# A change to a kernel

A Trainium2 kernel in raw Bass. Each change is traced through the code before it is run; then its result is given, and at the end why.

## The inputs

From the reference program:

~~~python
kernel_name = 'mk_adj_preln_d2_adj_r2_09c14d'
_drawn_inputs = setup_inputs
def setup_inputs(seed: int=0):
    np.random.seed(seed)
    _w = jnp.asarray
    def _rec_inputs():
        import jax
        import jax.numpy as jnp
        _gk = jax.random.key(seed)
        x = -9.806e-05 + 1 * jax.random.normal(jax.random.fold_in(_gk, 1), (4096, 128), jnp.float32)
        _w = (1.0 + jnp.arange(4096, dtype=jnp.float32)) ** (-0.5)
        _w = _w / _w.mean()
        _pij = jnp.clip(0.00195312 * _w[:, None] * _w[None, :], 0.0, 1.0)
        _a = jax.random.uniform(jax.random.fold_in(_gk, 2), (4096, 4096)) < _pij
        _a = jnp.logical_or(_a, jnp.eye(4096, dtype=bool))
        _af = _a.astype(jnp.float32)
        _af = _af * jax.random.uniform(jax.random.fold_in(_gk, 3), (4096, 4096), jnp.float32, 0.05, 1)
        adj = _af
        return (x, adj)
    x, adj = _rec_inputs()
    def _L0_gnn_setup():
        import jax, jax.numpy as jnp
        import numpy as np
        def _lap_mul(A, x):
            d = 1.0 / jnp.sqrt(jnp.sum(A, axis=-1))
            return d[:, None] * (A @ (d[:, None] * x))
        key = jax.random.key(seed)
        k1, k2, k3, k4, k5, k6 = jax.random.split(key, 6)
        N, D_IN, D_OUT = (2048, 128, 128)
        x = jax.random.normal(k1, (N, D_IN), dtype=jnp.float32)
        A = jax.random.uniform(k2, (N, N), dtype=jnp.float32)
        s1 = 1.0 / np.sqrt(D_IN)
        W1 = jax.random.uniform(k3, (D_IN, D_OUT), minval=-s1, maxval=s1, dtype=jnp.float32)
        b1 = jax.random.uniform(k4, (D_OUT,), minval=-s1, maxval=s1, dtype=jnp.float32)
        W2 = jax.random.uniform(k5, (D_IN, D_OUT), minval=-s1, maxval=s1, dtype=jnp.float32)
        b2 = jax.random.uniform(k6, (D_OUT,), minval=-s1, maxval=s1, dtype=jnp.float32)
        return {'x': x, 'A': A, 'W1': W1, 'b1': b1, 'W2': W2, 'b2': b2, 'sigma': 1, 'k': 4}
    _L0_gnn_all = _L0_gnn_setup()
    _L0_gnn_in = {k: v for k, v in _L0_gnn_all.items() if k in ('W1', 'b1', 'W2', 'b2')}
    del _L0_gnn_all
    def _L1_gnn_setup():
        import jax, jax.numpy as jnp
        import numpy as np
        N, IN_F, OUT_F = (4096, 128, 128)
        key = jax.random.key(seed)
        k1, k2, k3 = jax.random.split(key, 3)
        x = jax.random.normal(k1, (N, IN_F), dtype=jnp.float32)
        adj = jax.random.uniform(k2, (N, N), dtype=jnp.float32)
        limit = np.sqrt(6.0 / (IN_F + OUT_F)).astype(np.float32)
        weight = jax.random.uniform(k3, (IN_F, OUT_F), dtype=jnp.float32, minval=-limit, maxval=limit)
        return {'x': x, 'adj': adj, 'weight': weight}
    _L1_gnn_all = _L1_gnn_setup()
    _L1_gnn_in = {k: v for k, v in _L1_gnn_all.items() if k in ('weight',)}
    del _L1_gnn_all
    return {'x': x, 'adj': adj, 'L0_gnn_W1': _L0_gnn_in['W1'], 'L0_gnn_b1': _L0_gnn_in['b1'], 'L0_gnn_W2': _L0_gnn_in['W2'], 'L0_gnn_b2': _L0_gnn_in['b2'], 'L1_gnn_weight': _L1_gnn_in['weight']}
def setup_inputs(seed=0):
    import zlib
    import numpy as np
    out = dict(_drawn_inputs(seed))
    spreads = {}
    factors = {}
    for name, (base, spread) in spreads.items():
        noise = np.random.default_rng([zlib.crc32(name.encode()), seed]).standard_normal(out[name].shape)
        drawn = base * np.exp(spread * noise) if base else spread * noise
        out[name] = jnp.asarray(drawn.astype(out[name].dtype))
    for name, factor in factors.items():
        out[name] = (out[name] * factor).astype(out[name].dtype)
    return out
~~~

## The kernel

This version passes the check below. Parts that the changes do not touch are left out, as marked.

~~~python
from contextlib import ExitStack
import concourse.bass as bass
from concourse import mybir
F32 = mybir.dt.float32
F32R = mybir.dt.float32r
BF16 = mybir.dt.bfloat16
U32 = mybir.dt.uint32
ALU = mybir.AluOpType
ACT = mybir.ActivationFunctionType
AX_X = mybir.AxisListType.X
ds = bass.ds
P = 128
N = 4096
D = 128
CH = 512
NC = N // CH
SUB = CH // P
NR = N // P
HALF = SUB // 2 * CH
K = 4
EPS = 1e-5
SLOPE = 0.1
SLOTS = 13
RING = NC
SCH = 2
GRP = 8
KEPT = 2
DROPPED = {(r, J) for J in range(NC) for r in range(J) if J - r > KEPT}
PARTS = 4
ROWS_FIRST = True
DEPTH_A = 3
DEPTH_D = 4
def first_reads(R):
    return list(range(R)) + list(range(R, NC)) if ROWS_FIRST else list(range(R, NC)) + list(range(R))
Z = dict(u=2, rows=2, make=3, turn=3, squares=4, hi=5, lo=5)
NEG = dict(parts=5, spread=6, copy=7)
Z_TURNS = NC + 7
def stage(R):
    if R == NC:
        return [(None, [r]) for r in range(NC)]
    early = max(R - 1, 0)
    turns = [(J, list(range(i * early // NC, (i + 1) * early // NC))) for i, J in enumerate(first_reads(R))]
    return turns + ([(None, [R - 1])] if R else [])
def plan_phase_a():
    rows = [(R, J) for R in range(NC) for J in first_reads(R) if J < R]
    cols = [(r, J) for J in range(NC) for r in range(J + 1)]
    freed = {}
    for R in range(NC + 1):
        for i, (_, rs) in enumerate(stage(R)):
            freed.update({(r, R - 1): (R, i) for r in rs})
    loads, sums = [], 0
    for R in range(NC):
        order = [(R, J, True) for J in first_reads(R)]
        order += [(r, R, False) for r in range(R) if (r, R) in DROPPED]
        for i, (r, J, first) in enumerate(order):
            sums += first
            ld = dict(r=r, J=J, reduced=sums if first else 0, row=0, col=0)
            if first and (r, J) in DROPPED:
                ld["key"] = (R, i)
            elif J < r:
                ld["row"] = rows.index((r, J)) + 1
                ld["key"] = (R, i + 1)
            else:
                ld["col"] = cols.index((r, J)) + 1
                ld["key"] = freed[r, J]
            loads.append(ld)
    owner, count = [None] * SLOTS, [0] * SLOTS
    for ld in loads:
        s = min(range(SLOTS), key=lambda i: (-1,) if owner[i] is None else owner[i]["key"])
        ld["slot"], ld["before"] = s, owner[s]
        owner[s] = ld
        count[s] += 1
        ld["landed"] = 16 * count[s]
    return loads
def adds(n):
    R, J = divmod(n, NC)
    return (NC - 1) * R + (J if J == 1 else max(J - 1, 0))
LOADS = plan_phase_a()
SUMMED = [ld for ld in LOADS if ld["reduced"]]
ROWBLK = {(ld["r"], ld["J"]): ld for ld in LOADS if ld["row"]}
COLBLK = {(ld["r"], ld["J"]): ld for ld in LOADS if ld["col"]}
N_ROW, N_COL = len(ROWBLK), len(COLBLK)
A_HALVES = 2 * N_COL
C_CHUNKS = NC - SCH
C_HALVES = 2 * NC * C_CHUNKS
TURNS = [("C", c, J) for c in range(SCH, NC) for J in range(NC)]
TURNS += [("D", 0, J) for J in range(NC - 1)] + [("D", 1, J) for J in range(3)] + [("D", 0, NC - 1)]
TURNS += [("D", 1, J) for J in range(3, NC)]
HOLD = TURNS.index(("D", 0, NC - 1))
STAGE = {c: dict(add=8 * c + 12, v=8 * c + 14, w2=8 * c + 14, x1=8 * c + 16, x3=8 * c + 20, lo=8 * c + 21)
         for c in range(4)}
STAGE[4] = dict(add=40, v=42, w2=42, x1=44, x3=47, lo=48)
STAGE[5] = dict(add=44, v=46, w2=46, x1=48, x3=50, lo=51)
STAGE[6] = dict(add=49, v=51, w2=51, x1=52, x3=53, lo=54)
STAGE[7] = dict(add=55, v=56, w2=56, x1=57, x3=58, lo=58)
LN_BEFORE = [(3, 0), (4, 1), (5, 2), (7, 0), (7, 2)] + [None] * 3
WEIGH = {(c, q): 8 * c + 4 + 2 * q for c in range(4) for q in range(SUB)}
WEIGH.update({(4 + i // SUB, i % SUB): g for i, g in enumerate(
    (36, 37, 38, 39, 40, 41, 42, 43, 45, 46, 47, 48, 51, 52, 53, 54))})
def due(stage, g):
    return [c for c in range(NC) if STAGE[c][stage] == g]
def weighs(g, hf):
    ops = []
    for (c, q), at in WEIGH.items():
        if c < 4:
            ops += [(c, q, 1 + 2 * (g - at) + hf)] if at <= g <= at + 1 and 2 * (g - at) + hf < K - 1 else []
        elif g == at:
            ops += [(c, q, k) for k in ((1,) if hf == 0 else (2, 3))]
    return ops
def build(nc, x, at, w1, b1, w2, b2, w3, out):
    with ExitStack() as ctx:
        def sb(name, shape, dt=F32, stack=ctx):
            return stack.enter_context(nc.sbuf_tensor(name, shape, dt))
        def sem(name):
            return ctx.enter_context(nc.semaphore(name))
        h = sb("h", [P, NR, D])
        ut = sb("ut", [P, 2, CH])
        zt = sb("zt", [P, 2, SUB, D])
        negsq = sb("negsq", [P, N], BF16)
        x2s = sb("x2s", [P, GRP, D])
        with ExitStack() as c:
            near_odd = sb("near_odd", [P, SUB, D], F32, c)
        zslot = sb("zslot", [P, 2, 2, P], F32R)
        w1s, w2s, w3s = (sb(n, [D, D]) for n in ("w1s", "w2s", "w3s"))
        b1s, b2s = sb("b1s", [P, D]), sb("b2s", [P, D])
        ident = sb("ident", [P, P])
        ident16 = sb("ident16", [P, P], BF16)
        ones16 = sb("ones16", [P, P], BF16)
        ones = sb("ones", [P, 1])
        neghalf = sb("neghalf", [P, NR])
        poshalf = sb("poshalf", [P, K])
        stats = sb("stats", [P, NR, 6])
        meanvar = sb("meanvar", [P, NR, 2])
        vareps = sb("vareps", [P, NR])
        rstd = sb("rstd", [P, NR])
        negmean = sb("negmean", [P, NR])
        shift = sb("shift", [P, NR])
        deg = sb("deg", [P, NR])
        dis = sb("dis", [P, NR])
        sq = sb("sq", [P, NR])
        sqv = sb("sqv", [P, 3, NR])
        sqp = sb("sqp", [P, 3, NR], BF16)
        dis2 = sb("dis2", [P, NR])
        putby = sb("putby", [P, SUB])
        s4 = sb("s4", [P, NR, K])
        idx = sb("idx", [P, NR, K], U32)
        top = sb("top", [P, GRP, 8])
        topi = sb("topi", [P, GRP, 8], U32)
        dist = sb("dist", [P, GRP, 4, K])
# ... lines 150 to 155 left out
        with ExitStack() as a:
# ... lines 157 to 159 left out
            split_a = sb("split_a", [P, DEPTH_A, 2, HALF], F32R, a)
            blk = sb("blk", [P, SLOTS, SUB, CH], F32, a)
        with ExitStack() as g:
            even = []
# ... lines 164 to 169 left out
        with ExitStack() as s:
            score = sb("score", [P, 2, N], F32, s)
        split_d = sb("split_d", [P, DEPTH_D, 2, HALF], F32R)
        odd = negsq[:, :].bitcast(F32).rearrange("p (q k f) -> p q k f", q=SUB, k=K)
        near = [[x2s[:, SUB + q, :] for q in range(SUB)],
                [near_odd[:, q, :] for q in range(SUB)]]
        def xg(c, q, k):
            return odd[:, q, k, :] if c % 2 else even[q % 2][:, q // 2, k, :]
        ps = ctx.enter_context(nc.psum_tensor("ps", [P, NC, CH], F32))
        x2d = nc.dram_tensor("x2_rows", (N, D), F32, kind="Internal").ap()
        x_in, w_in, b_in, xb_in = (sem(n) for n in ("x_in", "w_in", "b_in", "xb_in"))
        blk_in = [sem(f"blk_in{i}") for i in range(SLOTS)]
        ring_in = [sem(f"ring_in{i}") for i in range(RING)]
        consts, ident_z, ident_ok = sem("consts"), sem("ident_z"), sem("ident_ok")
# ... lines 184 to 189 left out
        zt_mm, zhi_ok, zlo_ok, sqv_ok, sqp_mm, negsq_ok = (
            sem(n) for n in ("zt_mm", "zhi_ok", "zlo_ok", "sqv_ok", "sqp_mm", "negsq_ok"))
        zslot_ok, zz_mm, score_ok, top_ok, topi_ok = (
            sem(n) for n in ("zslot_ok", "zz_mm", "score_ok", "top_ok", "topi_ok"))
        dist_ok, s4_ok, deg2_ok, dis2_ok, x2_ok, x2hi_ok, x2lo_ok, x2_used, idx_ok = (
            sem(n) for n in ("dist_ok", "s4_ok", "deg2_ok", "dis2_ok", "x2_ok", "x2hi_ok", "x2lo_ok",
                             "x2_used", "idx_ok"))
        x2_out = [sem("x2_out0"), sem("x2_out1")]
# ... lines 198 to 205 left out
        def static(v):
            return isinstance(v, int)
        def wait_apart(eng, signal, value):
            eng.wait_ge(signal, value)
            eng.sem_inc(waited)
        block = ctx.enter_context(nc.Block())
        @block.sync
        def _(sp):
            sp.dma_start(xp[:, :, :], x[:, :, :]).then_inc(x_in, 16)
            for n, ld in enumerate(LOADS):
                old = ld["before"]
                if n == 2:
                    for dst, src in ((w1s, w1), (w2s, w2), (w3s, w3)):
                        sp.dma_start(dst[:, :], src[:, :]).then_inc(w_in, 16)
                    for dst, src in ((b1s, b1), (b2s, b2)):
                        sp.dma_start(dst[:, :], src.rearrange("(a f) -> a f", a=1).broadcast_to([P, D])).then_inc(b_in, 16)
                if old is not None:
# ... lines 223 to 226 left out
                    if old["col"]:
                        sp.wait_ge(lo_made, 2 * old["col"])
                sp.dma_start(blk[:, ld["slot"], :, :], at[ld["r"], ld["J"]]).then_inc(blk_in[ld["slot"]], 16)
            sp.wait_ge(lo_made, A_HALVES)
            sp.wait_ge(split_used, A_HALVES)
            def load_s(J, half):
                for c in range(SCH):
                    slot = SUB + 2 * half + c
                    sp.dma_start(ring[:, slot, :, :], at[c, J]).then_inc(ring_in[slot], 16)
            load_s(0, 0)
            load_s(1, 1)
            for J in range(SUB):
                sp.dma_start(ring[:, J, :, :], at[SCH, J]).then_inc(ring_in[J], 16)
            with sp.Fori(0, NC // 2 - 1) as it:
                for half in range(2):
                    sp.wait_ge(x2_used, it * GRP + SUB * (half + 1))
                    for c in range(SCH):
                        slot = SUB + 2 * half + c
                        sp.dma_start(ring[:, slot, :, :], at[c, ds(it * 2 + (2 + half), 1)].rearrange(
                            "a p s c -> (a p) s c")).then_inc(ring_in[slot], 16)
            for half in range(2):
                sp.wait_ge(x2_used, NR - SUB * (2 - half) + SUB)
                for c in range(SCH):
                    slot = SUB + 2 * half + c
                    sp.dma_start(ring[:, slot, :, :], at[SCH, slot]).then_inc(ring_in[slot], 16)
            sp.dma_start(zt[:, 0, :, :], x[:, 0:SUB, :]).then_inc(xb_in, 16)
            for g in range(NC, len(TURNS)):
                for c in due("x1", g + 4):
                    if c:
                        sp.wait_ge(xb_ok, c)
# ... lines 257 to 259 left out
                sp.wait_ge(lo_made, A_HALVES + 2 * before + 2)
                sp.dma_start(ring[:, J, :, :], at[c, J]).then_inc(ring_in[J], 16)
            with sp.Fori(2, NC) as k:
                for J in range(NC):
                    sp.wait_ge(lo_made, k * (2 * NC) + (A_HALVES + C_HALVES - 2 * NC + 2 * J + 2))
                    sp.dma_start(ring[:, J, :, :], at[ds(k, 1), J].rearrange(
                        "a p s c -> (a p) s c")).then_inc(ring_in[J], 16)
            sp.wait_ge(y_sent[0], 16 * NC // 2)
            sp.wait_ge(y_sent[1], 16 * NC // 2)
        def ring_landed(eng, J, loads_before):
            base = NC // 2 if J >= SUB else 0
            eng.wait_ge(ring_in[J], loads_before * 16 + 16 * (base + 1))
        @block.tensor
        def _(pe):
            def split_half(bank, n, hf, w, wcol, first, last, slot=0):
                in_a = static(n) and n < A_HALVES
                part_of = split_a[:, n % DEPTH_A] if in_a else split_d[:, slot]
                for sub in range(SUB // 2):
                    c0 = wcol + (hf * (SUB // 2) + sub) * P
                    for g, (wi, ai) in enumerate(((0, 0), (1, 0), (0, 1))):
                        mm = pe.matmul(ps[:, bank, :] if static(bank) else
                                       ps[:, ds(bank, 1), :].rearrange("p a c -> p (a c)"),
                                       w[wi][:, c0:c0 + P],
                                       part_of[:, ai, sub * CH:(sub + 1) * CH],
                                       start=first and sub == 0 and g == 0,
                                       stop=last and sub == SUB // 2 - 1 and g == 2, skip_group_check=True)
                return mm
            def deg_sum(R):
                pe.wait_ge(added, adds(NC * (R + 1)))
                if R == 0:
                    pe.wait_ge(consts, 1)
                if R == NC - 1:
                    pe.wait_ge(room_made, 2)
                for q in range(SUB):
                    to = ps[:, 0, q:q + 1] if R == NC - 1 else ps[:, NC - 1, R * SUB + q:R * SUB + q + 1]
                    mm = pe.matmul(to, ut[:, R % 2, q * P:(q + 1) * P], ones[:, :], start=R < NC - 1,
                                   stop=R < NC - 1, skip_group_check=True)
                mm.then_inc(deg_mm, 1)
            def row_block(R, J):
                ld = ROWBLK[R, J]
                pe.wait_ge(blk_in[ld["slot"]], ld["landed"])
                pe.wait_ge(xp_ok, SUB * (J + 1))
                if (R, J) == (NC - 1, 0):
                    pe.wait_ge(deg_ok, NC - 1)
                for sub in range(SUB):
                    mm = pe.matmul(ps[:, R, :], xp[:, J * SUB + sub, :], blk[:, ld["slot"], sub, :],
                                   start=(J == 0 and sub == 0), stop=False, skip_group_check=True)
                mm.then_inc(row_done, 1)
            def col_block(r, J):
                ld = COLBLK[r, J]
                if r == 0:
                    pe.wait_ge(xlo_ok, J + 1)
                    if J == NC - 1:
                        pe.wait_ge(restored, 1)
                for hf in range(2):
                    n = 2 * (ld["col"] - 1) + hf
                    pe.wait_ge(lo_made, n + 1)
                    split_half(r, n, hf, [xst[:, J % 2, 0, :], xst[:, J % 2, 1, :]], 0,
                               J == 0 and hf == 0, J == NC - 1 and hf == 1).then_inc(split_used, 1)
            def z_rows(c):
                pe.wait_ge(u_ok, c + 1)
                pe.wait_ge(w_in, 48)
                for q in range(SUB):
                    mm = pe.matmul(ps[:, c, q * D:(q + 1) * D], ut[:, c % 2, q * P:(q + 1) * P], w1s[:, :],
                                   start=True, stop=True, skip_group_check=True)
                mm.then_inc(zw_mm, 1)
            def z_turn(c):
                pe.wait_ge(z_ok, c + 1)
                for q in range(SUB):
                    mm = pe.transpose(ps[:, c, q * P:(q + 1) * P], zt[:, c % 2, q, :], ident[:, :])
                mm.then_inc(zt_mm, 1)
            for R in range(NC):
                for J, rs in stage(R):
                    if J is None:
                        deg_sum(R)
                    for r in rs:
                        col_block(r, R - 1)
                    if J is not None and J < R:
                        row_block(R, J)
                if R == 0:
                    deg_sum(0)
            def spread_negsq(g):
                pe.wait_ge(sqv_ok, 6 * (g + 1))
                pe.wait_ge(ident_ok, 2)
                pe.wait_ge(zlo_ok, 2 * g + 2)
                for r in range(2 * SUB * g, 2 * SUB * (g + 1)):
                    mm = pe.matmul(ps[0:3, r // SUB, (r % SUB) * P:(r % SUB + 1) * P], sqp[:, :, r], ident16[:, :],
                                   start=True, stop=True, skip_group_check=True)
                mm.then_inc(sqp_mm, 1)
# ... lines 349 to 358 left out
            def zz(r, u):
                pe.wait_ge(zslot_ok, 2 * r + 2)
                for q in range(4):
                    unit = r * 4 + q
                    if not (static(r) and r == 0 and q < 2):
                        pe.wait_ge(score_ok, unit - 1)
                    for b in range(2):
                        bank = 4 + 2 * (q % 2) + b
                        cols = slice((2 * q + b) * CH, (2 * q + b + 1) * CH)
                        pe.matmul(ps[:, bank, :], ones16[:, :], negsq[:, cols], start=True, stop=False)
                        for g, (wi, mi) in enumerate(((0, 0), (1, 0), (0, 1))):
                            mm = pe.matmul(ps[:, bank, :], zslot[:, u % 2, wi, :], pan[mi][:, cols],
                                           start=False, stop=(g == 2))
                    mm.then_inc(zz_mm, 1)
            def product_s(r, u, it):
                if u % SUB == 0:
                    for c in range(SCH):
                        slot = SUB + 2 * (u // SUB) + c
                        pe.wait_ge(ring_in[slot], it * 16 + 16)
                pe.wait_ge(x2_ok, r + 1)
                for c in range(SCH):
                    mm = pe.matmul(ps[:, c, :], x2s[:, u, :], ring[:, SUB + 2 * (u // SUB) + c, u % SUB, :],
                                   start=static(r) and r == 0, stop=False, skip_group_check=True)
                mm.then_inc(x2_used, 1)
            pe.wait_ge(negsq_ok, NC // 2)
            pe.wait_ge(consts, 1)
            zz(0, 0)
            zz(1, 1)
            for u in range(GRP):
                zz(u + 2, u)
                if u:
                    product_s(u - 1, u - 1, 0)
            with pe.Fori(1, NR // GRP - 1) as it:
                for u in range(GRP):
                    zz(it * GRP + (u + 2), u)
                    product_s(it * GRP + (u - 1), (u - 1) % GRP, it)
            for u in range(GRP):
                r = NR - GRP + u
                if r + 2 < NR:
                    zz(r + 2, u)
                product_s(r - 1, (u - 1) % GRP, NR // GRP - 1)
            product_s(NR - 1, GRP - 1, NR // GRP - 1)
            def product(bank, n0, panels, J):
                for hf in range(2):
                    pe.wait_ge(lo_made, n0 + (2 * J + hf + 1))
                    mm = split_half(bank, n0, hf, panels, J * CH, J == 0 and hf == 0, False, (2 * J + hf) % DEPTH_D)
                    mm.then_inc(split_used, 1)
                return mm
            def bank_of(c):
                return ps[:, c, :] if static(c) else ps[:, ds(c, 1), :].rearrange("p a c -> p (a c)")
            def add_neighbours(c):
                for q in range(SUB):
                    pe.wait_ge(weighed, (K - 1) * (c * SUB + q + 1))
                    mm = pe.matmul(bank_of(c)[:, q * P:(q + 1) * P], near[c % 2][q], ident[:, :],
                                   start=False, stop=(q == SUB - 1), skip_group_check=True)
                    mm.then_inc(g_mm, 1)
            def rows_w(c, w, ready, parity_col, done):
                pe.wait_ge(ready, c + 1)
                for q in range(SUB):
                    mm = pe.matmul(bank_of(c)[:, q * D:(q + 1) * D], ut[:, parity_col, q * P:(q + 1) * P], w[:, :],
                                   start=True, stop=True, skip_group_check=True)
                mm.then_inc(done, 1)
            x2w = [x2p[0][:, :], x2p[1][:, :]]
            panw = [pan[0][:, :], pan[1][:, :]]
            pe.wait_ge(x2lo_ok, NR)
            for g, (phase, c, J) in enumerate(TURNS):
                if phase == "D":
                    pe.wait_ge(x3lo_ok, J + 1)
                for hf in range(2):
                    n = 2 * g + hf
                    pe.wait_ge(lo_made, A_HALVES + n + 1)
                    split_half(c, A_HALVES + n, hf, x2w if phase == "C" else panw, J * CH, J == 0 and hf == 0, False,
                               n % DEPTH_D).then_inc(split_used, 1)
                for ch in due("add", g):
                    add_neighbours(ch)
                for ch in due("w2", g):
                    rows_w(ch, w2s, v_ok, 0, w2_mm)
                if g == HOLD + 2:
                    rows_w(0, w3s, t_ok, 1, w3_mm)
            with pe.Fori(2, NC) as k:
                n0 = k * (2 * NC) + (A_HALVES + C_HALVES)
                for J in range(NC):
                    product(k, n0, panw, J)
                    if J == 1:
                        rows_w(k - 1, w3s, t_ok, 1, w3_mm)
            rows_w(NC - 1, w3s, t_ok, 1, w3_mm)
        @block.scalar
        def _(act):
            def hi_half(src, buf, slot):
                nc.scalar.activation(buf[:, slot, 0, :], src, ACT.Copy).then_inc(hi_made, 1)
            act.wait_ge(ln_ok, 1)
            for r in range(NR):
                nc.scalar.activation(h[:, r, :], xp[:, r, :], ACT.Relu, bias=shift[:, r:r + 1],
                                     scale=rstd[:, r:r + 1]).then_inc(h_ok, 1)
            def u_copy(c):
                act.wait_ge(split_used, 2 * COLBLK[c, NC - 1]["col"])
                if c >= 2:
                    act.wait_ge(zw_mm, c - 1)
                nc.scalar.copy(ut[:, c % 2, :], ps[:, c, :]).then_inc(u_ok, 1)
            def z_squares(c):
                act.wait_ge(z_ok, c + 1)
                if c:
                    act.wait_ge(sq_ok, SUB * c)
                for q in range(SUB):
                    nc.scalar.activation(x2s[:, q, :], zt[:, c % 2, q, :], ACT.Square,
                                         accum_out=sq[:, c * SUB + q:c * SUB + q + 1]).then_inc(sq_ok, 1)
            def z_hi(c):
                act.wait_ge(zt_mm, c + 1)
                act.wait_ge(row_done, N_ROW)
                nc.scalar.activation(pan[0][:, c * CH:(c + 1) * CH], ps[:, c, :], ACT.Copy).then_inc(zhi_ok, 1)
            def hi_col(r, J, hf):
                ld = COLBLK[r, J]
                n = 2 * (ld["col"] - 1) + hf
                act.wait_ge(blk_in[ld["slot"]], ld["landed"])
                if n >= DEPTH_A:
                    act.wait_ge(split_used, n - DEPTH_A + 1)
                hi_half(blk[:, ld["slot"], 2 * hf:2 * hf + 2, :].rearrange("p a c -> p (a c)"), split_a, n % DEPTH_A)
# ... lines 476 to 499 left out
                    nc.scalar.copy(negsq[0:3, 2 * g * CH:(2 * g + 2) * CH],
                                   ps[0:3, 2 * g:2 * g + 2, :].rearrange("p a c -> p (a c)")).then_inc(negsq_ok, 1)
            def copy_scores(r, u):
                if not (static(r) and r < 2):
                    act.wait_ge(topi_ok, r - 1)
                for q in range(4):
                    act.wait_ge(zz_mm, r * 4 + (q + 1))
                    nc.scalar.copy(score[:, u % 2, 2 * q * CH:(2 * q + 2) * CH],
                                   ps[:, 4 + 2 * (q % 2):6 + 2 * (q % 2), :].rearrange("p a c -> p (a c)")
                                   ).then_inc(score_ok, 1)
            def row(t, r):
                return t[:, r, :] if static(r) else t[:, ds(r, 1), :].rearrange("p a f -> p (a f)")
            def col(t, r):
                return t[:, r:r + 1] if static(r) else t[:, ds(r, 1)]
            def panel(t, r):
                return t[:, r * P:(r + 1) * P] if static(r) else t[:, ds(r * P, P)]
            def neighbours(r, u):
                act.wait_ge(dist_ok, 4 * r + 4)
                nc.scalar.activation(row(s4, r), dist[:, u, 3, :], ACT.Exp, scale=-0.5,
                                     accum_out=ssum[:, u:u + 1]).then_inc(s4_ok, 1)
                act.wait_ge(dis2_ok, r + 1)
                nc.scalar.activation(x2s[:, u, :], row(h, r), ACT.Copy, scale=col(dis2, r)).then_inc(x2_ok, 1)
                nc.scalar.activation(panel(x2p[0], r), row(h, r), ACT.Copy, scale=col(dis2, r)).then_inc(x2hi_ok, 1)
                act.wait_ge(x2_ok, r + 1)
                act.dma_start(x2d[r * P:(r + 1) * P, :] if static(r) else x2d[ds(r * P, P), :],
                              x2s[:, u, :]).then_inc(x2_out[u // SUB], 16)
            act.wait_ge(sq_ok, NR)
            copy_scores(0, 0)
            def turn_s(it):
                for u in range(GRP):
                    r = it * GRP + u
                    if not (static(it) and r + 1 == NR):
                        copy_scores(r + 1, u + 1)
                    if u % SUB == 1 and not (static(it) and it == 0):
                        act.wait_ge(x2_out[u // SUB], it * (16 * SUB))
                    if not (static(it) and r == 0):
                        neighbours(r - 1, (u - 1) % GRP)
            turn_s(0)
            with act.Fori(1, NR // GRP - 1) as it:
                turn_s(it)
            turn_s(NR // GRP - 1)
            neighbours(NR - 1, GRP - 1)
            def hi_block(n0, J, loads_before):
                ring_landed(act, J, loads_before)
                for hf in range(2):
                    act.wait_ge(split_used, n0 + (2 * J + hf - DEPTH_D + 1))
                    hi_half(ring[:, J, 2 * hf:2 * hf + 2, :].rearrange("p a c -> p (a c)"), split_d,
                            (2 * J + hf) % DEPTH_D)
            def bank_of(c):
                return ps[:, c, :] if static(c) else ps[:, ds(c, 1), :].rearrange("p a c -> p (a c)")
            def v_copy(c):
                act.wait_ge(g_mm, c * SUB + SUB)
                if not (static(c) and c == 0):
                    act.wait_ge(w2_mm, c)
                nc.scalar.copy(ut[:, 0, :], bank_of(c)).then_inc(v_ok, 1)
            def x3(c):
                act.wait_ge(lnsc_ok, c * 5 + 5)
                if not (static(c) and c == 0):
                    act.wait_ge(x3lo_ok, c)
                for q in range(SUB):
                    nc.scalar.activation(x2s[:, q, :], row(h, c * SUB + q), ACT.Relu, bias=lnsc[:, 4, q:q + 1],
                                         scale=lnsc[:, 2, q:q + 1]).then_inc(x3_ok, 1)
                act.wait_ge(x3_ok, c * SUB + SUB)
                nc.scalar.activation(pan[0][:, c * CH:(c + 1) * CH] if static(c) else pan[0][:, ds(c * CH, CH)],
                                     x2s[:, 0:SUB, :].rearrange("p a f -> p (a f)"), ACT.Copy).then_inc(x3hi_ok, 1)
            def t_copy(c):
                act.wait_ge(split_used, A_HALVES + 2 * HOLD + 2 if static(c) and c == 0 else
                            c * (2 * NC) + (A_HALVES + C_HALVES + 2 * NC))
                if not (static(c) and c == 0):
                    act.wait_ge(w3_mm, c)
                nc.scalar.copy(ut[:, 1, :], bank_of(c)).then_inc(t_ok, 1)
            act.wait_ge(topi_ok, NR)
            def weigh_first(c, q):
                r = c * SUB + q
                if c >= 2:
                    act.wait_ge(g_mm, r - 2 * SUB + 1)
                act.wait_ge(gathered[r % (2 * SUB)], 16 * K * (c // 2 + 1))
                nc.scalar.activation(near[c % 2][q], xg(c, q, 0), ACT.Copy, scale=s4[:, r, 0:1]).then_inc(weigh0, 1)
            for g, (phase, c, J) in enumerate(TURNS):
                before = sum(t[2] == J for t in TURNS[:g])
                ring_landed(act, J, before)
                for hf in range(2):
                    n = 2 * g + hf
                    act.wait_ge(split_used, A_HALVES + n - DEPTH_D + 1)
                    hi_half(ring[:, J, 2 * hf:2 * hf + 2, :].rearrange("p a c -> p (a c)"), split_d, n % DEPTH_D)
                for (ch, q), at_g in WEIGH.items():
                    if at_g == g + 1:
                        weigh_first(ch, q)
                for ch in due("v", g):
                    v_copy(ch)
                for ch in due("x3", g):
                    x3(ch)
                if g == HOLD + 2:
                    t_copy(0)
            def turn_d(k):
                n0 = k * (2 * NC) + (A_HALVES + C_HALVES)
                for J in range(NC):
                    hi_block(n0, J, k + C_CHUNKS)
                    if J == 0:
                        t_copy(k - 1)
            with act.Fori(2, NC) as k:
                turn_d(k)
            t_copy(NC - 1)
        @block.vector
        def _(dve):
            def lo_half(src, buf, slot):
                nc.vector.tensor_tensor(buf[:, slot, 1, :], src, buf[:, slot, 0, :].bitcast(F32),
                                        ALU.subtract).then_inc(lo_made, 1)
            dve.wait_ge(x_in, 16)
            for r in range(NR):
                nc.vector.bn_stats(stats[:, r, :], xp[:, r, :]).then_inc(stats_ok, 1)
            dve.wait_ge(stats_ok, NR)
            for r in range(NR):
                nc.vector.bn_aggr(meanvar[:, r, :], stats[:, r, :]).then_inc(mv_ok, 1)
            def z_make(c):
                dve.wait_ge(zw_mm, c + 1)
                dve.wait_ge(b_in, 32)
                if c >= 2:
                    dve.wait_ge(zt_mm, c - 1)
                    dve.wait_ge(sq_ok, SUB * (c - 1))
                for q in range(SUB):
                    r = c * SUB + q
                    nc.vector.scalar_tensor_tensor(zt[:, c % 2, q, :], ps[:, c, q * D:(q + 1) * D], dis[:, r:r + 1],
                                                   b1s[:, :], ALU.mult, ALU.add).then_inc(zt_part, 1)
                dve.wait_ge(zt_part, SUB * (c + 1))
                zz = zt[:, c % 2, :, :].rearrange("p q f -> p (q f)")
                nc.vector.scalar_tensor_tensor(zz, zz, SLOPE, zz, ALU.mult, ALU.max).then_inc(z_ok, 1)
            def z_lo(c):
                dve.wait_ge(zhi_ok, c + 1)
                nc.vector.tensor_tensor(pan[1][:, c * CH:(c + 1) * CH], ps[:, c, :],
                                        pan[0][:, c * CH:(c + 1) * CH].bitcast(F32), ALU.subtract).then_inc(zlo_ok, 1)
            def degree_sum(n):
                ld = SUMMED[n]
                dve.wait_ge(blk_in[ld["slot"]], ld["landed"])
                if n >= PARTS:
                    dve.wait_ge(added, adds(n - PARTS + 1))
                nc.vector.tensor_reduce(part[:, n % PARTS, :], blk[:, ld["slot"], :, :].rearrange("p s c -> p c s"),
                                        AX_X, ALU.add).then_inc(summed, 1)
            bank0 = ps[:, 0, 0:SUB]
            def lo_col(r, J):
                ld = COLBLK[r, J]
                for hf in range(2):
                    n = 2 * (ld["col"] - 1) + hf
                    dve.wait_ge(hi_made, n + 1)
                    lo_half(blk[:, ld["slot"], 2 * hf:2 * hf + 2, :].rearrange("p a c -> p (a c)"), split_a,
                            n % DEPTH_A)
            for R in range(NC):
                for i, (J, rs) in enumerate(stage(R)):
                    if J is not None:
                        degree_sum(NC * R + i)
# ... lines 650 to 671 left out
            def negsq_parts(g):
                c = slice(2 * SUB * g, 2 * SUB * (g + 1))
                dve.wait_ge(sq_ok, 2 * SUB * (g + 1))
                nc.vector.tensor_scalar(sqv[:, 0, c], sq[:, c], -0.5, None, ALU.mult).then_inc(sqv_ok, 1)
                dve.wait_ge(sqv_ok, 6 * g + 1)
                for i in range(3):
                    nc.vector.tensor_copy(sqp[:, i, c], sqv[:, i, c]).then_inc(sqv_ok, 1)
                    dve.wait_ge(sqv_ok, 6 * g + 2 * i + 2)
                    if i < 2:
                        nc.vector.tensor_tensor(sqv[:, i + 1, c], sqv[:, i, c], sqp[:, i, c],
                                                ALU.subtract).then_inc(sqv_ok, 1)
                        dve.wait_ge(sqv_ok, 6 * g + 2 * i + 3)
            for t in range(Z_TURNS):
                if t < NC:
                    lo_col(t, NC - 1)
                if 0 <= t - Z["make"] < NC:
                    z_make(t - Z["make"])
                if 0 <= t - Z["lo"] < NC:
                    z_lo(t - Z["lo"])
                if t - NEG["parts"] in range(1, NC, 2):
                    negsq_parts((t - NEG["parts"]) // 2)
            with dve.Fori(0, NR // GRP) as it:
                for u in range(GRP):
# ... lines 695 to 697 left out
                    wait_apart(dve, top_ok, r + 1)
                    nc.vector.max_index(topi[:, u, :], top[:, u, :], score[:, u % 2, :]).then_inc(topi_ok, 1)
            def lo_block(n0, J):
                for hf in range(2):
                    dve.wait_ge(hi_made, n0 + (2 * J + hf + 1))
                    lo_half(ring[:, J, 2 * hf:2 * hf + 2, :].rearrange("p a c -> p (a c)"), split_d,
                            (2 * J + hf) % DEPTH_D)
            def weigh(c, q, k):
                r = c * SUB + q
                if k == 1:
                    dve.wait_ge(weigh0, r + 1)
                else:
                    dve.wait_ge(weighed, r * (K - 1) + k - 1)
                acc = near[c % 2][q]
                nc.vector.scalar_tensor_tensor(acc, xg(c, q, k), s4[:, r, k:k + 1], acc,
                                               ALU.mult, ALU.add).then_inc(weighed, 1)
            def row(t, r):
                return t[:, r, :] if static(r) else t[:, ds(r, 1), :].rearrange("p a f -> p (a f)")
            def col(t, r):
                return t[:, r:r + 1] if static(r) else t[:, ds(r, 1)]
            def bank_of(c):
                return ps[:, c, :] if static(c) else ps[:, ds(c, 1), :].rearrange("p a c -> p (a c)")
            def x1_rows(c):
                dve.wait_ge(w2_mm, c + 1)
                dve.wait_ge(xb_ok, c + 1)
                for q in range(SUB):
                    r = c * SUB + q
                    nc.vector.scalar_tensor_tensor(h[:, r, :], ps[:, c, q * D:(q + 1) * D], dis2[:, r:r + 1],
                                                   zt[:, 1, q, :], ALU.mult, ALU.add).then_inc(x1_ok, 1)
                for q in range(SUB):
                    dve.wait_ge(x1_ok, c * SUB + q + 1)
# ... lines 729 to 733 left out
                if c:
                    dve.wait_ge(x3_ok, c * SUB)
                nc.vector.tensor_scalar(lnsc[:, 0, :], lnmv[:, :, 1], EPS, None, ALU.add).then_inc(lnsc_ok, 1)
                nc.vector.tensor_scalar(lnsc[:, 3, :], lnmv[:, :, 0], -1.0, None, ALU.mult).then_inc(lnsc_ok, 1)
            def x3_lo(c):
                dve.wait_ge(x3hi_ok, c + 1)
                hi = pan[0][:, c * CH:(c + 1) * CH] if static(c) else pan[0][:, ds(c * CH, CH)]
                lo = pan[1][:, c * CH:(c + 1) * CH] if static(c) else pan[1][:, ds(c * CH, CH)]
                nc.vector.tensor_tensor(lo, x2s[:, 0:SUB, :].rearrange("p a f -> p (a f)"), hi.bitcast(F32),
                                        ALU.subtract).then_inc(x3lo_ok, 1)
            def y_rows(c, par):
                dve.wait_ge(w3_mm, c + 1)
                for q in range(SUB):
                    r = c * SUB + q
                    nc.vector.scalar_tensor_tensor(row(h, r), bank_of(c)[:, q * D:(q + 1) * D], col(dis, r),
                                                   row(h, r), ALU.mult, ALU.add).then_inc(y_ok, 1)
            dve.wait_ge(split_used, A_HALVES)
            for g, (phase, c, J) in enumerate(TURNS):
                for hf in range(2):
                    n = 2 * g + hf
                    dve.wait_ge(hi_made, A_HALVES + n + 1)
                    lo_half(ring[:, J, 2 * hf:2 * hf + 2, :].rearrange("p a c -> p (a c)"), split_d, n % DEPTH_D)
                    for op in weighs(g, hf):
                        weigh(*op)
                for ch in due("x1", g):
                    x1_rows(ch)
                for ch in due("lo", g):
                    x3_lo(ch)
                if g == HOLD + 3:
                    y_rows(0, 0)
# ... lines 764 to 771 left out
        def _(pool):
# ... lines 773 to 784 left out
            pool.wait_ge(consts, 1)
            nc.gpsimd.tensor_scalar(vareps[:, :], meanvar[:, :, 1], EPS, 1.0, ALU.add, ALU.mult).then_inc(ln_step, 1)
            nc.gpsimd.tensor_scalar(negmean[:, :], meanvar[:, :, 0], -1.0, 0.0, ALU.mult, ALU.add).then_inc(ln_step, 1)
            pool.wait_ge(ln_step, 2)
            nc.gpsimd.tensor_tensor(rstd[:, :], vareps[:, :], neghalf[:, :], ALU.pow).then_inc(ln_step, 1)
            pool.wait_ge(ln_step, 3)
            nc.gpsimd.tensor_tensor(shift[:, :], negmean[:, :], rstd[:, :], ALU.mult).then_inc(ln_ok, 1)
            for R in range(NC):
                for J in range(1, NC):
                    n = R * NC + J
                    pool.wait_ge(summed, n + 1)
                    if J == 1 and R >= 2:
                        pool.wait_ge(deg_mm, R - 1)
                    if J > 1:
                        pool.wait_ge(added, adds(n))
                    nc.gpsimd.tensor_tensor(ut[:, R % 2, :], part[:, 0, :] if J == 1 else ut[:, R % 2, :],
                                            part[:, n % PARTS, :], ALU.add).then_inc(added, 1)
                pool.wait_ge(deg_ok, R + 1)
                c = slice(R * SUB, (R + 1) * SUB)
                nc.gpsimd.tensor_tensor(dis[:, c], deg[:, c], neghalf[:, c], ALU.pow).then_inc(dis_ok, 1)
            def stage_z(r, u):
                if not (static(r) and r < 2):
                    pool.wait_ge(zz_mm, r * 4 - 4)
                for i in range(2):
                    src = pan[i][:, r * P:(r + 1) * P] if static(r) else pan[i][:, ds(r * P, P)]
                    nc.gpsimd.tensor_copy(zslot[:, u % 2, i, :], src.bitcast(F32)).then_inc(zslot_ok, 1)
            def row(t, r):
                return t[:, r, :] if static(r) else t[:, ds(r, 1), :].rearrange("p a f -> p (a f)")
            def col(t, r):
                return t[:, r:r + 1] if static(r) else t[:, ds(r, 1)]
            def panel(t, r):
                return t[:, r * P:(r + 1) * P] if static(r) else t[:, ds(r * P, P)]
            def distances(r, u):
                pool.wait_ge(topi_ok, r + 1)
                nc.gpsimd.tensor_copy(row(idx, r), topi[:, u, 0:K]).then_inc(idx_ok, 1)
                nc.gpsimd.tensor_scalar(dist[:, u, 0, :], top[:, u, 0:K], -2.0, 0.0, ALU.mult, ALU.add).then_inc(dist_ok, 1)
                pool.wait_ge(dist_ok, r * 4 + 1)
                nc.gpsimd.tensor_tensor(dist[:, u, 1, :], dist[:, u, 0, :], col(sq, r).broadcast_to([P, K]),
                                        ALU.add).then_inc(dist_ok, 1)
                wait_apart(pool, dist_ok, r * 4 + 2)
                nc.gpsimd.tensor_scalar(dist[:, u, 2, :], dist[:, u, 1, :], 0.0, 1e-10, ALU.max, ALU.add).then_inc(dist_ok, 1)
                pool.wait_ge(dist_ok, r * 4 + 3)
                nc.gpsimd.tensor_tensor(dist[:, u, 3, :], dist[:, u, 2, :], poshalf[:, :], ALU.pow).then_inc(dist_ok, 1)
                pool.wait_ge(s4_ok, r + 1)
                nc.gpsimd.tensor_tensor(deg2[:, u:u + 1], ssum[:, u:u + 1], col(deg, r), ALU.add).then_inc(deg2_ok, 1)
                pool.wait_ge(deg2_ok, r + 1)
                nc.gpsimd.tensor_tensor(col(dis2, r), deg2[:, u:u + 1], neghalf[:, 0:1], ALU.pow).then_inc(dis2_ok, 1)
                pool.wait_ge(x2hi_ok, r + 1)
                nc.gpsimd.tensor_tensor(panel(x2p[1], r), x2s[:, u, :], panel(x2p[0], r).bitcast(F32),
                                        ALU.subtract).then_inc(x2lo_ok, 1)
            pool.wait_ge(zlo_ok, NC)
            stage_z(0, 0)
# ... lines 837 to 847 left out
            def add_b2(c):
                pool.wait_ge(xb_in, c * 16 + 16)
                if not (static(c) and c == 0):
                    pool.wait_ge(x1_ok, c * SUB)
                nc.gpsimd.tensor_tensor(zt[:, 1, :, :], zt[:, 0, :, :],
                                        b2s[:, :].rearrange("p (a f) -> p a f", a=1).broadcast_to([P, SUB, D]),
                                        ALU.add).then_inc(xb_ok, 1)
            for half in range(2):
                pool.wait_ge(x2_out[half], 8 * NR)
            def gather(c, q):
                r, i = c * SUB + q, (c * SUB + q) % (2 * SUB)
                if c >= 2:
                    pool.wait_ge(weighed, (K - 1) * (r - 2 * SUB + 1))
                nc.gpsimd.tensor_copy(idxs[:, i, :], idx[:, r, :]).then_inc(idxs_ok, 1)
                wait_apart(pool, idxs_ok, r + 1)
                for k in range(K):
                    nc.gpsimd.indirect_dma_start(
                        out=xg(c, q, k), out_offset=None, in_=x2d[:, :],
                        in_offset=bass.IndirectOffsetOnAxis(ap=idxs[:, i, k:k + 1], axis=0),
                    ).then_inc(gathered[i], 16)
            def ln_factors(c):
                n = 5 * c
                pool.wait_ge(lnsc_ok, n + 2)
                nc.gpsimd.tensor_tensor(lnsc[:, 1, :], lnsc[:, 0, :], neghalf[:, 0:SUB], ALU.pow).then_inc(lnsc_ok, 1)
                pool.wait_ge(lnsc_ok, n + 3)
                nc.gpsimd.tensor_tensor(lnsc[:, 2, :], lnsc[:, 1, :], dis[:, c * SUB:(c + 1) * SUB],
                                        ALU.mult).then_inc(lnsc_ok, 1)
                pool.wait_ge(lnsc_ok, n + 4)
                nc.gpsimd.tensor_tensor(lnsc[:, 4, :], lnsc[:, 3, :], lnsc[:, 2, :], ALU.mult).then_inc(lnsc_ok, 1)
                if c + 1 < NC:
                    add_b2(c + 1)
            for c in range(NC):
                for q in range(SUB):
                    for ch in range(NC):
                        if LN_BEFORE[ch] == (c, q):
                            ln_factors(ch)
                    gather(c, q)
                if c == 0:
# ... lines 886 to 894 left out
def kernel(x, adj, L0_gnn_W1, L0_gnn_b1, L0_gnn_W2, L0_gnn_b2, L1_gnn_weight):
# ... lines 896 to 898 left out
    xr = np.ascontiguousarray(np.asarray(x).reshape(NR, P, D).transpose(1, 0, 2))
    at = np.ascontiguousarray(np.asarray(adj).reshape(NC, CH, NC, SUB, P).transpose(0, 2, 4, 3, 1))
    arrays = {"in_x": xr, "in_at": at}
    for name, w in (("w1", L0_gnn_W1), ("b1", L0_gnn_b1), ("w2", L0_gnn_W2), ("b2", L0_gnn_b2), ("w3", L1_gnn_weight)):
        arrays["in_" + name] = np.ascontiguousarray(np.asarray(w))
    nc = bacc.Bacc("TRN2", target_bir_lowering=False, num_devices=1)
    ap = {n: nc.dram_tensor(n, a.shape, mybir.dt.from_np(a.dtype), kind="ExternalInput").ap() for n, a in arrays.items()}
    out = nc.dram_tensor("out_rows", (P, NR, D), F32, kind="ExternalOutput").ap()
# ... lines 907 to 911 left out
~~~

## The check

Each version is built for the chip and then run in the instruction-level simulator with its race detector on. The run must end, and the outputs must be finite and agree with the reference within bounds. A version can fail by a data race, a semaphore race, a deadlock, NaN or inf, wrong values, a read of memory that it has not written, or a refusal by the build. The simulator fills memory that was never written with NaN and refuses most reads of bytes that still belong to an earlier tile.

## Change 1, to the kernel above

~~~diff
--- before.py
+++ after.py
@@ -20,7 +20,7 @@
 K = 4
 EPS = 1e-5
 SLOPE = 0.1
-SLOTS = 13
+SLOTS = 12
 RING = NC
 SCH = 2
 GRP = 8
@@ -86,6 +86,7 @@
 TURNS = [("C", c, J) for c in range(SCH, NC) for J in range(NC)]
 TURNS += [("D", 0, J) for J in range(NC - 1)] + [("D", 1, J) for J in range(3)] + [("D", 0, NC - 1)]
 TURNS += [("D", 1, J) for J in range(3, NC)]
+FIRST_HI = 3
 HOLD = TURNS.index(("D", 0, NC - 1))
 STAGE = {c: dict(add=8 * c + 12, v=8 * c + 14, w2=8 * c + 14, x1=8 * c + 16, x3=8 * c + 20, lo=8 * c + 21)
          for c in range(4)}
@@ -94,18 +95,18 @@
 STAGE[6] = dict(add=49, v=51, w2=51, x1=52, x3=53, lo=54)
 STAGE[7] = dict(add=55, v=56, w2=56, x1=57, x3=58, lo=58)
 LN_BEFORE = [(3, 0), (4, 1), (5, 2), (7, 0), (7, 2)] + [None] * 3
-WEIGH = {(c, q): 8 * c + 4 + 2 * q for c in range(4) for q in range(SUB)}
-WEIGH.update({(4 + i // SUB, i % SUB): g for i, g in enumerate(
+WEIGH = {(0, q): 8 + 4 * q for q in range(SUB)}
+WEIGH.update({(c, q): 16 * c + 8 + 4 * q for c in range(1, 4) for q in range(SUB)})
+WEIGH.update({(4 + i // SUB, i % SUB): 2 * g for i, g in enumerate(
     (36, 37, 38, 39, 40, 41, 42, 43, 45, 46, 47, 48, 51, 52, 53, 54))})
 def due(stage, g):
     return [c for c in range(NC) if STAGE[c][stage] == g]
 def weighs(g, hf):
     ops = []
-    for (c, q), at in WEIGH.items():
-        if c < 4:
-            ops += [(c, q, 1 + 2 * (g - at) + hf)] if at <= g <= at + 1 and 2 * (g - at) + hf < K - 1 else []
-        elif g == at:
-            ops += [(c, q, k) for k in ((1,) if hf == 0 else (2, 3))]
+    for (c, q), start in WEIGH.items():
+        steps = ((1,), (2,), (3,)) if c < 4 else ((1,), (2, 3))
+        if 0 <= 2 * g + hf - start < len(steps):
+            ops += [(c, q, k) for k in steps[2 * g + hf - start]]
     return ops
 def build(nc, x, at, w1, b1, w2, b2, w3, out):
     with ExitStack() as ctx:
@@ -397,7 +398,6 @@
                 if r + 2 < NR:
                     zz(r + 2, u)
                 product_s(r - 1, (u - 1) % GRP, NR // GRP - 1)
-            product_s(NR - 1, GRP - 1, NR // GRP - 1)
             def product(bank, n0, panels, J):
                 for hf in range(2):
                     pe.wait_ge(lo_made, n0 + (2 * J + hf + 1))
@@ -420,15 +420,18 @@
                 mm.then_inc(done, 1)
             x2w = [x2p[0][:, :], x2p[1][:, :]]
             panw = [pan[0][:, :], pan[1][:, :]]
-            pe.wait_ge(x2lo_ok, NR)
             for g, (phase, c, J) in enumerate(TURNS):
                 if phase == "D":
                     pe.wait_ge(x3lo_ok, J + 1)
+                if g < NC:
+                    pe.wait_ge(x2lo_ok, SUB * (J + 1))
                 for hf in range(2):
                     n = 2 * g + hf
                     pe.wait_ge(lo_made, A_HALVES + n + 1)
                     split_half(c, A_HALVES + n, hf, x2w if phase == "C" else panw, J * CH, J == 0 and hf == 0, False,
                                n % DEPTH_D).then_inc(split_used, 1)
+                if g == 0:
+                    product_s(NR - 1, GRP - 1, NR // GRP - 1)
                 for ch in due("add", g):
                     add_neighbours(ch)
                 for ch in due("w2", g):
@@ -538,7 +541,6 @@
             with act.Fori(1, NR // GRP - 1) as it:
                 turn_s(it)
             turn_s(NR // GRP - 1)
-            neighbours(NR - 1, GRP - 1)
             def hi_block(n0, J, loads_before):
                 ring_landed(act, J, loads_before)
                 for hf in range(2):
@@ -568,7 +570,7 @@
                 if not (static(c) and c == 0):
                     act.wait_ge(w3_mm, c)
                 nc.scalar.copy(ut[:, 1, :], bank_of(c)).then_inc(t_ok, 1)
-            act.wait_ge(topi_ok, NR)
+            act.wait_ge(topi_ok, NR - 1)
             def weigh_first(c, q):
                 r = c * SUB + q
                 if c >= 2:
@@ -580,10 +582,14 @@
                 ring_landed(act, J, before)
                 for hf in range(2):
                     n = 2 * g + hf
+                    if n == DEPTH_D // 2:
+                        act.wait_ge(topi_ok, NR)
+                    if n == FIRST_HI:
+                        neighbours(NR - 1, GRP - 1)
                     act.wait_ge(split_used, A_HALVES + n - DEPTH_D + 1)
                     hi_half(ring[:, J, 2 * hf:2 * hf + 2, :].rearrange("p a c -> p (a c)"), split_d, n % DEPTH_D)
-                for (ch, q), at_g in WEIGH.items():
-                    if at_g == g + 1:
+                for (ch, q), start in WEIGH.items():
+                    if start // 2 == g + 1:
                         weigh_first(ch, q)
                 for ch in due("v", g):
                     v_copy(ch)
~~~

### Trace

1. Hunks in order.
 - `SLOTS` 13→12: `blk` is 8 KiB smaller, there is one `blk_in` semaphore fewer, and `LOADS` is replanned.
 - `FIRST_HI = 3`: a new constant.
 - `WEIGH`/`weighs`: times are now in half turns.
 - PE: `product_s(NR - 1, ...)` leaves its old place. `x2lo_ok >= NR` becomes `SUB * (J + 1)` for g < 8. The product goes after turn 0's halves (banks 0, 1, 2; `x2s`, `ring`).
 - ACT: `neighbours(NR - 1, ...)` moves to n == 3. `topi_ok` falls to NR - 1, with NR awaited at n == 2. The `weigh_first` test uses `start // 2`.

2. Can 12 slots deadlock SP? A load takes the slot with the least key. This is safe if that owner is freed without needing the new load or any load behind it on SP.
 - Blocks held for columns are those with J - r <= 2, plus the reloads of column R.
 - At the end of stage 5 the held blocks are (0..5,5), (5,6), (5,7), (4,6), which is 9. At the end of stage 6 they are (0..6,6), (6,7), (5,7), also 9.
 - Stage 7 starts with 9 held and 3 slots with expired keys. (7,0), (7,1), (7,2) take those. (7,3) then takes a slot with key (7,1), freed by turn 0 or 1.

3. The tails are the tightest place.
 - In stage 6, `early` = 5, so column 5 is freed at turns 1, 3, 4, 6, 7, with r = 5 at turn 8. Reloads (0..3,6) come after load (6,7).
 - Even with r = 3, 4, 5 of column 5 unfreed, the live set is 3 + (5,6), (4,6), (6,6), (5,7), (6,7) + 4 = 12. Those three wait only on stage-6 loads already issued.
 - In stage 7 before turn 7, two column-6 blocks remain. With (5,7), (6,7), (7,7) and five reloads the count is 10.
 - Stage 0 loads 8 blocks into 12 empty slots. No cycle appears.

4. Does the slot reuse stay ordered? For a column owner, `sp.wait_ge(lo_made, 2 * old["col"])` follows the ACT read as well, since DVE waits `hi_made`. The waits for reduced and row owners are left out (223 to 226) but are keyed per `ld`, not per slot count. `landed` counts per slot. The layout of `ring`, `pan`, `x2p` and `even` is also left out, so whether anything there lies over a particular `blk` slot cannot be settled; the allocation itself only shrinks.

5. Does `weighs` move any operation?
 - Old (0,0): at = 4, k = 1 at (4,0), 2 at (4,1), 3 at (5,0). New start = 8: 2g+hf-8 = 0, 1, 2 gives the same.
 - c = 3, q = 3 was 34 and is now start 68 = 2·34.
 - For c >= 4, start = 2·at and steps (1,), (2,3) match the old halves.
 - `start // 2 == g + 1` matches because all starts are even. Nothing moves.

6. Is the weaker `topi_ok` wait safe? `split_d` is allocated after context `s` closes, so it starts where `score` starts. `score` holds 2·4096·4 = 32 KiB. `split_d` holds 4·2·1024·4 = 32 KiB, so slots 0, 1 cover `score[:, 0]` and slots 2, 3 cover `score[:, 1]`.
 - Row 30 has u = 6, half 0; row 31 has u = 7, half 1.
 - `topi_ok >= 31` means `max_index` of row 30 is finished, so n = 0, 1 write only dead bytes.
 - n = 2 is `DEPTH_D // 2`, preceded by `act.wait_ge(topi_ok, NR)`, and row 31 is then finished. DVE's own `lo_half` writes come after its loop and after `hi_made`. This closes by exact bytes.

7. Does the move of `neighbours(31)` and `product_s(31)` make a cycle?
 - ACT issues hi 0 and hi 1, then waits `topi_ok` 32. DVE reaches that from `copy_scores(31)`, already done in `turn_s`. Hi 2 waits `split_used >= A_HALVES - 1`, long met.
 - At n = 3, `neighbours(31)` waits `dist_ok` 128 and `dis2_ok` 32. Pool needs `topi_ok`, `s4_ok` and `x2hi_ok`, all from DVE or from ACT's earlier lines.
 - PE at g = 0 needs `lo_made` A+1 and A+2, from hi 0 and hi 1, plus `x2lo_ok` 4. It then stops at `x2_ok` 32, which ACT gives without waiting on g = 1. Hi 3 waits only `split_used >= A_HALVES`.
 - SP's last ring loads wait `x2_used` 28 and 32; slots 6, 7 are needed at g = 6, 7, after PE's g = 0. No cycle.

8. Does PE read panels in time? Turn J reads `x2p` columns J·512 to J·512+511, which are rows 4J..4J+3. `x2lo_ok >= 4(J+1)` covers both panels, because Pool's low half reads the high one. At J = 7 the wait is 32. Later turns reuse finished panels.

9. PSUM: turn 0 accumulates in bank 2 and `product_s` in banks 0, 1. The zero region is one bank (Trainium skill, PSUM page), so interleaving cannot clear another sum. `product_s(31)` uses start = False onto rows 0..30; the last PE loop still issues products 23 to 30. `add_neighbours(0)` at g = 12 comes after.

10. `x2s` slots 4..7 are also `near[0]`. Can `weigh_first(0, 0)` at ACT turn 3 overwrite something unread?
 - Before it, hi n = 7 waited `split_used >= A_HALVES + 4`, which includes g = 1. PE issues g = 1 after `product_s(31)`, and the Trainium skill (TensorE page) says matmuls complete in program order. PE's reads are closed.
 - Pool's reads for low halves were formerly covered through PE's `x2lo_ok >= NR`; at g = 1 PE now has only 8. However, `weigh_first` waits `gathered[...]`. Those DMAs are issued by Pool after `idxs_ok`, whose copy follows `distances(31)` on Pool's queue. The Trainium skill calls that queue strict FIFO per core, so every core has finished the earlier subtraction.
 - The outgoing DMA is covered by `pool.wait_ge(x2_out[half], 8 * NR)`: 16 transfers of 16 per half, row 31 included.

11. Does `neighbours(31)` overwrite slot 7 too early? `product_s(23)` precedes `zz(31)` on PE, and `copy_scores(31)` waited `zz_mm` 128. The outgoing copy of row 23 is covered by the u = 5 wait on `x2_out[1]` >= 192. Pool's read of row 23 precedes its `dist_ok` increments for row 31. Closed.

12. Do others need the removed `x2lo_ok` wait? `x1_rows` reads `dis2` after `w2_mm`, issued at g = 14, past the wait of 32 at g = 7. `s4` of late rows is read on ACT itself, or by DVE after `weigh0`. Every operand kind used was already used on that engine.

13. Weighing: no failure follows from the printed lines. The riskiest new access is hi 0 and hi 1 writing `split_d` while DVE still scans row 31; the `DEPTH_D // 2` wait with the 16 KiB split closes it. The residual risk is the unseen overlay beside the shorter `blk`. The forecast is a pass.

Verdict before the run: it passes the check (chance of passing: 77 in 100).

### Result

The version passed the check.

## Why change 1 passed

A near version deadlocked:

~~~text
DeadlockException: Deadlock detected!
simulate(): machine quiescent with 58 timeline(s) still parked — deadlock:
  core 0 I-2653: parked on SemWait { wait: SyncWait { sync_type: semaphore, id: 142, ant_name: Some("lo_made"), wait_mode: sem_ge_imm, wait_value: Some(99), wait_reg: None }, receive_overhead_ns: 29 }
  core 0 I-2672: parked on DeviceA
~~~

From that version to this one:

~~~diff
--- before.py
+++ after.py
@@ -21,5 +21,5 @@
 EPS = 1e-5
 SLOPE = 0.1
-SLOTS = 13
+SLOTS = 12
 RING = NC
 SCH = 2
@@ -96,8 +96,7 @@
 STAGE[7] = dict(add=55, v=56, w2=56, x1=57, x3=58, lo=58)
 LN_BEFORE = [(3, 0), (4, 1), (5, 2), (7, 0), (7, 2)] + [None] * 3
-for _ in [0]:
-    STAGE[0] = dict(add=14, v=16, w2=16, x1=18, x3=21, lo=22)
-WEIGH = {(c, q): 8 * c + 4 + 2 * q + (2 if c == 0 else 0) for c in range(4) for q in range(SUB)}
-WEIGH.update({(4 + i // SUB, i % SUB): g for i, g in enumerate(
+WEIGH = {(0, q): 8 + 4 * q for q in range(SUB)}
+WEIGH.update({(c, q): 16 * c + 8 + 4 * q for c in range(1, 4) for q in range(SUB)})
+WEIGH.update({(4 + i // SUB, i % SUB): 2 * g for i, g in enumerate(
     (36, 37, 38, 39, 40, 41, 42, 43, 45, 46, 47, 48, 51, 52, 53, 54))})
 def due(stage, g):
@@ -105,9 +104,8 @@
 def weighs(g, hf):
     ops = []
-    for (c, q), at in WEIGH.items():
-        if c < 4:
-            ops += [(c, q, 1 + 2 * (g - at) + hf)] if at <= g <= at + 1 and 2 * (g - at) + hf < K - 1 else []
-        elif g == at:
-            ops += [(c, q, k) for k in ((1,) if hf == 0 else (2, 3))]
+    for (c, q), start in WEIGH.items():
+        steps = ((1,), (2,), (3,)) if c < 4 else ((1,), (2, 3))
+        if 0 <= 2 * g + hf - start < len(steps):
+            ops += [(c, q, k) for k in steps[2 * g + hf - start]]
     return ops
 def build(nc, x, at, w1, b1, w2, b2, w3, out):
@@ -423,5 +421,4 @@
             x2w = [x2p[0][:, :], x2p[1][:, :]]
             panw = [pan[0][:, :], pan[1][:, :]]
-            pe.wait_ge(x2lo_ok, NR)
             for g, (phase, c, J) in enumerate(TURNS):
                 if phase == "D":
@@ -592,6 +589,6 @@
                     act.wait_ge(split_used, A_HALVES + n - DEPTH_D + 1)
                     hi_half(ring[:, J, 2 * hf:2 * hf + 2, :].rearrange("p a c -> p (a c)"), split_d, n % DEPTH_D)
-                for (ch, q), at_g in WEIGH.items():
-                    if at_g == g + 1:
+                for (ch, q), start in WEIGH.items():
+                    if start // 2 == g + 1:
                         weigh_first(ch, q)
                 for ch in due("v", g):
~~~

The place that could most easily have broken is the order of the `weighed` count. `weigh` for k >= 2 runs `dve.wait_ge(weighed, r * (K - 1) + k - 1)`, so each row's three sums must be issued before the next row's second. This rule comes from the code.

`WEIGH = {(0, q): 8 + 4 * q for q in range(SUB)}` keeps it right: row 3 starts at half turn 20 and row 4 at 24, and each takes three half turns.

The near version adds `(2 if c == 0 else 0)`, so (0, 3) and (1, 0) both have 12. Nine increments are done before turn 12. Its first half issues k = 1 for both rows, giving 11. In the second half (0, 3, 2) needs 10 and gives 12; then (1, 0, 2) needs 4 * 3 + 1 = 13. The only later increments stand behind it on the same queue, so DVE stops.

DVE had made the low half n = 25 by then, so `lo_made` stands at 72 + 26 = 98. The message shows a wait for `lo_made` 99, which is turn 13's first half on PE. The message's printed part does not name the DVE wait, but the count meets it exactly.

On a chip. No chip run of this version is shown, and a pass in the simulator leaves that open.

The trace in hindsight. The forecast was right. Step 5 decided it: recounted, the new `WEIGH` and `weighs` give every operation its former half turn, so the `weighed` order of the passing kernel is kept. The step proved sameness without counting that semaphore, so the near version's danger was not named. The pass settles, for the simulator, the doubts on 12 slots (steps 2 to 4) and on the early `split_d` writes. Step 4 left the row and reduced waits and the overlay open as left out; step 6 assumed where the allocator places `split_d`; step 10 took Pool's order partly over left-out lines.

To carry over. When work is rescheduled and its waits count one shared semaphore in row order, list the issue order at the border between two groups and check that no row's later step waits on a count that only operations behind it on the same queue can supply.
